# A change to a kernel

A Trainium2 kernel in raw Bass. Each change is traced through the code before it is run; then its result is given, and at the end why.

## The inputs

From the reference program:

~~~python
kernel_name = 'mk_recurrent_d1_jaxref_r8_d03f1b'
_drawn_inputs = setup_inputs
def setup_inputs(seed: int=0):
    np.random.seed(seed)
    _w = jnp.asarray
    def _L0_attn_setup():
        import jax, jax.numpy as jnp
        import numpy as np
        B, SQ, H = (2, 256, 256)
        NH = 16
        HN = H // NH
        key = jax.random.key(seed)
        ks = jax.random.split(key, 6)
        query = jax.random.normal(ks[0], (B, SQ, H), dtype=jnp.float32)
        k_in = jax.random.normal(ks[1], (B, SQ, H), dtype=jnp.float32)
        v_in = jax.random.normal(ks[2], (B, SQ, H), dtype=jnp.float32)
        Wqkv = jax.random.normal(ks[3], (3 * H, H), dtype=jnp.float32) * (1.0 / np.sqrt(H))
        Wproj = jax.random.normal(ks[4], (H, H), dtype=jnp.float32) * (1.0 / np.sqrt(H))
        bproj = jnp.zeros((H,), dtype=jnp.float32)
        return {'query': query, 'key': k_in, 'value': v_in, 'Wqkv': Wqkv, 'Wproj': Wproj, 'bproj': bproj}
    _L0_attn_in = _L0_attn_setup()
    def _L0_ffn_setup():
        import jax, jax.numpy as jnp
        import numpy as np
        L, N, E, H, K = (256, 8, 256, 1024, 8)
        key = jax.random.key(seed)
        ks = jax.random.split(key, 6)
        return {'x': jax.random.normal(ks[0], (L, N, E), dtype=jnp.float32), 'proj1': jax.random.normal(ks[1], (H, E), dtype=jnp.float32) * 0.02, 'proj1_bias': jax.random.normal(ks[2], (H,), dtype=jnp.float32) * 0.02, 'proj2': jax.random.normal(ks[3], (E, H), dtype=jnp.float32) * 0.02, 'proj2_bias': jax.random.normal(ks[4], (E,), dtype=jnp.float32) * 0.02, 'gate_w': jax.random.normal(ks[5], (E, K), dtype=jnp.float32)}
    _L0_ffn_in = _L0_ffn_setup()
    _d = {'L0_attn_query': _L0_attn_in['query'], 'L0_attn_key': _L0_attn_in['key'], 'L0_attn_value': _L0_attn_in['value'], 'L0_attn_Wqkv': _L0_attn_in['Wqkv'], 'L0_attn_Wproj': _L0_attn_in['Wproj'], 'L0_attn_bproj': _L0_attn_in['bproj'], 'L0_ffn_proj1': _L0_ffn_in['proj1'], 'L0_ffn_proj1_bias': _L0_ffn_in['proj1_bias'], 'L0_ffn_proj2': _L0_ffn_in['proj2'], 'L0_ffn_proj2_bias': _L0_ffn_in['proj2_bias'], 'L0_ffn_gate_w': _L0_ffn_in['gate_w']}
    _x0 = _d['L0_attn_query']
    _d['L0_attn_query'] = jax.random.normal(jax.random.fold_in(jax.random.key(seed), 1), (4, 256, 256), dtype=_x0.dtype)
    del _x0
    return _d
def setup_inputs(seed=0):
    import zlib
    import numpy as np
    out = dict(_drawn_inputs(seed))
    spreads = {'L0_attn_bproj': (0.0, 2.0)}
    factors = {'L0_attn_Wqkv': 6.253,
     'L0_attn_Wproj': 6.218,
     'L0_ffn_proj1': 5.661,
     'L0_ffn_proj1_bias': 8.0,
     'L0_ffn_proj2': 4.859,
     'L0_ffn_proj2_bias': 8.0}
    for name, (base, spread) in spreads.items():
        noise = np.random.default_rng([zlib.crc32(name.encode()), seed]).standard_normal(out[name].shape)
        drawn = base * np.exp(spread * noise) if base else spread * noise
        out[name] = jnp.asarray(drawn.astype(out[name].dtype))
    for name, factor in factors.items():
        out[name] = (out[name] * factor).astype(out[name].dtype)
    return out
~~~

## The kernel

This version passes the check below. Parts that the changes do not touch are left out, as marked.

~~~python
import concourse.bass as bass
from concourse import mybir
from contextlib import ExitStack
B, SQ, E = 4, 256, 256
NH, HN = 16, 16
F = 1024
P = 128
TOK = B * SQ
TT = TOK // P
HALF = TOK // 2
KC = E // P
FC = F // P
EPS = 1e-5
SCALE = HN ** -0.5
HP = NH // 2
GROUPS = B * 4
STK = 48
STM = STK + 2
WARM = 5
EARLY = TT // 2
ON_POOL = (2, 3, 4, 5, 6)
BY_ACT = (4, 6)
VW = HN + 1
THIRD = 14
PARTS = {"R1": 2, "RV": 2, "R2": 4}
S_PLAN = [("R1", 0, (3,)), ("R1", 1, (1, 2, 3)), ("R1", 2, (1, 3)), ("R1", 3, (1, 2, 3)), ("RV", 0, (1, 3)),
          ("R2", 0, (0, 2, 3, 5, 6)), ("R2", 1, (0, 1, 3, 5, 7)), ("R1", 4, (1, 3)), ("R1", 5, (1, 3)),
          ("R1", 6, (1, 3)), ("R1", 7, (1, 3))]
EARLY_TANH = {("R2", 0): [("TANH", 0), ("TANH", 1)], ("R1", 5): [("TANH", 2)], ("R1", 6): [("TANH", 3)]}
LATE_ST = [((0, ("S", 29)), (1, ("ST", 0)), (2, ("S", 30)), (3, ("ST", 1)), (4, ("S", 31)), (4, ("ST", 2)), (5, ("ST", 3)),
            (6, ("ST", 4)), (7, ("ST", 5))),
           ((0, ("ST", 6)), (1, ("ST", 7)), (1, ("TANH", 4)), (2, ("ST", 8)), (3, ("ST", 9)), (3, ("TANH", 5)),
            (4, ("ST", 10)), (5, ("ST", 11)), (5, ("GATE", 4)), (6, ("ST", 12)), (7, ("ST", 13)), (7, ("GATE", 5)))]
TOGETHER = [(0, 1, 2), (3, 4, 5), (6,), (7,), (8, 9), (10,), (11,)]
SPOTS = {("F2", 4): (4, 0), ("F2", 5): (5, 0), ("F2", 6): (4, 0), ("F2", 7): (5, 0),
         ("PV", 0): (6, 0), ("PV", 1): (6, 1), ("PV", 2): (7, 0), ("PV", 3): (6, 0), ("PV", 4): (6, 1), ("PV", 5): (7, 0),
         ("PV", 6): (6, 0), ("PV", 7): (6, 0), ("PV", 8): (6, 0), ("PV", 9): (6, 1), ("PV", 10): (6, 0), ("PV", 11): (6, 0),
         ("PV", 12): (7, 0), ("PV", 13): (6, 0), ("PV", 14): (7, 0), ("PV", 15): (0, 0),
         ("PJ", 0): (7, 0), ("PJ", 1): (7, 1), ("PJ", 2): (7, 0), ("PJ", 3): (7, 1), ("PJ", 4): (6, 0), ("PJ", 5): (7, 0),
         ("PJ", 6): (2, 0), ("PJ", 7): (4, 0)}
BESIDE = {("PV", 1): ("PV", 0), ("PV", 4): ("PV", 3), ("PV", 9): ("PV", 8),
          ("PJ", 1): ("PJ", 0), ("PJ", 3): ("PJ", 2)}
LAST = GROUPS - B
CHUNKS = (0, 2, 1, 3)
PAIRS = ([(j, b) for half in range(2) for j in range(2) for b in (2 * half, 2 * half + 1)]
         + [(j, b) for j in range(2, 4) for b in range(B)])
def members(kind, p, *part):
    if kind == "RV":
        return [("V", 1, 0), ("V", 1, 1)]
    return [({"R1": "F1", "R2": "F2"}[kind], n) + (part if kind == "R2" else ()) for n in (2 * p, 2 * p + 1)]
def pieces(kind, p):
    if (kind, p) == ("R2", 2):
        return [(kind, p, turn, part) for parts in ((0, 1, 2), (3,)) for turn in range(2) for part in parts]
    return [(kind, p, turn, part) for turn in range(2) for part in range(PARTS[kind])]
def build_order():
    order = [("XT", 0)] + 2 * [("KEEP", 7)]
    order += [("QA", i, a, b) for a, b in ((0, 0), (1, 0), (0, 1)) for i in (0, 1)]
    order += [("QA", i, a, b) for a, b in ((0, 0), (0, 1)) for i in (2, 3)]
    order += [("XT", 1)] + [("QA", i, 1, 0) for i in (2, 3)]
    order += [("QK", 0, i) for i in CHUNKS]
    order += [("XT", 2), ("V", 0, 0), ("XT", 3), ("V", 0, 1)] + [("QK", 1, i) for i in CHUNKS]
    units = [("S", w) for w in range(2 * GROUPS)]
    for kind, p, behind in S_PLAN:
        for n, piece in enumerate(pieces(kind, p)):
            order.append(piece)
            if n in behind:
                order.append(units.pop(0))
        order += members(kind, p, 3) + EARLY_TANH.get((kind, p), [])
    assert len(units) == 3
    def st(n):
        return [("ST", w) for w in range(n, n + 3)]
    def f2(p, *behind):
        steps = []
        for n, piece in enumerate(pieces("R2", p)):
            steps += [piece] + [step for at, step in behind if at == n]
        return steps + members("R2", p, 3)
    def pv(*groups):
        return [("PV", g) for g in groups]
    def pj(*tiles):
        return [("PJ", u, kc) for u in tiles for kc in range(KC)]
    def fin(*tiles):
        return [("FIN", u) for u in tiles]
    order += f2(2, *LATE_ST[0]) + pv(0, 1, 2) + f2(3, *LATE_ST[1]) + [("TURN", 0, 0)] + pv(3, 4, 5)
    order += st(14) + [("TURN", 1, 0), ("TURN", 0, 1), ("TANH", 6), ("TANH", 7)] + pv(6) + [("GATE", 6), ("GATE", 7)]
    order += st(17) + pj(0, 1) + fin(0, 1) + pv(7) + st(20) + [("TURN", 1, 1)] + pv(8, 9)
    order += st(23) + [("TURN", 0, 2)] + pj(2, 3) + pv(10) + fin(2, 3) + st(26) + pv(11, 12)
    order += st(29) + [("TURN", 1, 2)] + pv(13, 14, 15) + pj(4) + fin(4)
    for j in range(HP // 2):
        order.insert(order.index(("S", 2 * PAIRS.index((j, B - 1)) + 1)) + 1, ("MT", j))
    return order + pj(5) + [("PJ", 6, 0), ("PJ", 7, 0), ("FIN", 5), ("PJ", 6, 1), ("FIN", 6), ("PJ", 7, 1), ("FIN", 7)]
def layer_kernel(nc, x, wqkv, w1, b1, w2, b2, wp, bp, out):
    f32, f32r = mybir.dt.float32, mybir.dt.float32r
    ALU, ACT, AX = mybir.AluOpType, mybir.ActivationFunctionType, mybir.AxisListType
    order = build_order()
    def steps(*kinds):
        return [s for s in order if s[0] in kinds]
    ctx = ExitStack()
    with ctx:
        def sem(name):
            return ctx.enter_context(nc.semaphore(name))
        slab = 53184
        arena = ctx.enter_context(nc.sbuf_tensor("arena", [P, slab], f32))
        base = nc.sbuf_base - slab * 4
        used = [0]
        def at(name, shape, dtype, where=None):
            size = 4
            for n in shape[1:]:
                size *= n
            if where is None:
                where = used[0]
                used[0] += (size + 31) // 32 * 32
                assert used[0] <= slab * 4, (name, used[0])
            return nc.alloc_sbuf_tensor_at(name, shape, dtype, offset=base + where)
        KB = 1024
# ... lines 115 to 122 left out
        PT = at("PT", [P, 4, 2, 2, SQ], f32, stage_at)
        ctxn = at("ctxn", [P, KC, SQ], f32, stage_at + 16 * KB)
        ctxT = at("ctxT", [P, KC, SQ], f32, stage_at + 18 * KB)
        wph = at("wph", [P, KC, E], f32r, stage_at + 20 * KB)
        wpl = at("wpl", [P, KC, E], f32r, stage_at + 22 * KB)
        cTh = at("cTh", [P, 2, KC, SQ], f32r, stage_at + 24 * KB)
        cTl = at("cTl", [P, 2, KC, SQ], f32r, stage_at + 28 * KB)
        qs = at("qs", [P, HP, TOK], f32r)
        ks = at("ks", [P, HP, TOK], f32r)
        xTh_at = used[0]
        xTh = at("xTh", [P, KC, TOK], f32r)
# ... lines 134 to 137 left out
        bg = at("bg", [P, 2, E], f32, xTl_at + 4 * KB)
        ctxT_last = at("ctxT_last", [P, KC, SQ], f32, xTl_at + 6 * KB)
        w1h_at = used[0]
        w1h = at("w1h", [P, KC, F], f32r)
        PT_more = at("PT_more", [P, 2, 2, 2, SQ], f32, w1h_at)
        w1l_at = used[0]
        w1l = at("w1l", [P, KC, F], f32r)
        w1_raw = at("w1_raw", [P, KC, F], f32, w1l_at)
        PT_last = at("PT_last", [P, 2, 2, 2, SQ], f32, w1l_at)
        w2_at = used[0]
        w2s = at("w2s", [P, FC, 2, E], f32r)
# ... lines 149 to 158 left out
        VA = at("VA", [P, TT, NH, VW], f32)
        ident = at("ident", [P, P], f32)
        ones = at("ones", [2, SQ], f32)
        warm = at("warm", [P, HALF // 2], f32, stage_at + 28 * KB)
        cd = at("cd", [P, 3, SQ], f32)
        b1s = at("b1s", [P, FC], f32)
        b2s = at("b2s", [P, E], f32)
# ... lines 166 to 170 left out
        rstd = at("rstd", [P, TT], f32)
        negm = at("negm", [P, HP // 2, 2, 2, B, 2], f32)
        mt = at("mt", [P, HP // 2, 32], f32)
        mm = at("mm", [P, HP // 2, 2, 32], f32r)
        rc = at("rc", [P, 3, SQ // 32], f32)
        bank = ctx.enter_context(nc.psum_tensor("bank", [P, 8, HALF], f32))
        x_in = [sem(f"x_in{b}") for b in range(B)]
# ... lines 178 to 180 left out
        stored = [sem(f"stored{u}") for u in range(TT)]
        ident_set, ident_ready, ones_ready, va_ones, mhalf_set = (
            sem(n) for n in ("ident_set", "ident_ready", "ones_ready", "va_ones", "mhalf_set"))
        wqk_hi, wqk_lo, wv_hi, wv_lo, w1_hi, w1_lo, w2_hi, w2_lo = (
            sem(n) for n in ("wqk_hi", "wqk_lo", "wv_hi", "wv_lo", "w1_hi", "w1_lo", "w2_hi", "w2_lo"))
# ... lines 186 to 191 left out
        stacked = [[sem(f"stacked{h}{q}") for q in range(2)] for h in range(2)]
        ones_rows, turn_made = sem("ones_rows"), sem("turn_made")
        s_made, max_done, st_made, exp_done = sem("s_made"), sem("max_done"), sem("st_made"), sem("exp_done")
        mt_done, m_hi, m_lo = sem("mt_done"), sem("m_hi"), sem("m_lo")
        m_rows = [sem(f"m_rows{j}") for j in range(HP // 2)]
        pv_made, cd_out, rc_done, norm_done, norm_pool = (
            sem(n) for n in ("pv_made", "cd_out", "rc_done", "norm_done", "norm_pool"))
        turned, ct_hi, ct_lo, wp_hi, wp_lo = (sem(n) for n in ("turned", "ct_hi", "ct_lo", "wp_hi", "wp_lo"))
        f2_made, f2_out, b2_half, yh_side, yh_done, yh_part, yh_pool, th_done, gate_done, gate_part, gate_pool, bg_done, xb_done = (
            sem(n) for n in ("f2_made", "f2_out", "b2_half", "yh_side", "yh_done", "yh_part", "yh_pool", "th_done",
                              "gate_done", "gate_part",
                              "gate_pool", "bg_done", "xb_done"))
        pj_made, gated, fin_done, fin_pool = sem("pj_made"), sem("gated"), sem("fin_done"), sem("fin_pool")
        first_f1 = order.index(("R1", 0, 0, 0))
        def banks():
            home, free, taken, turn, count = {}, {}, {}, 0, {}
            def place(n, s):
                nonlocal turn
                kind = s[0]
                late = s[:2] in SPOTS
                if kind == "XT":
                    home[s] = (2 * (s[1] % 2), 2 * (s[1] % 2) + 1)
                elif kind == "S":
                    home[s] = (2 * (s[1] % 2), 2 * (s[1] % 2) + 1)
                elif kind == "ST":
                    slot = s[1] % 2 if s[1] < THIRD else (s[1] - THIRD) % 3
                    home[s] = (2 * slot, 2 * slot + 1)
                elif late:
                    home[s] = (SPOTS[s[:2]][0],)
                else:
                    home[s] = (4 + turn % 4,)
                    turn += 1
                beside = BESIDE.get(s[:2])
                free[s] = list(dict.fromkeys(w for k in home[s] for who, w in taken.get(k, ()) if who != beside))
                whole = kind != "PJ" or s[2] == KC - 1
                if whole:
                    count[kind] = count.get(kind, 0) + 1
                done = {"XT": xt_lo, "QK": qk_lo, "V": v_out, "F1": gelu_done, "F2": yh_done if late else f2_out,
                        "S": max_done, "ST": exp_done, "PV": cd_out, "PJ": gated}[kind]
                for k in home[s]:
                    taken[k] = [e for e in taken.get(k, ()) if e[0] == beside]
                    if whole:
                        value = count[kind] * (KC if kind == "XT" else 1) - (EARLY if kind == "F2" and late else 0)
                        taken[k].append((s[:2], (done, value)))
            for n, s in enumerate(order):
                if s[0] == "QA":
                    home[s] = (4 + s[1],)
                elif s[0] in PARTS:
                    if s[2:] == (0, 0):
                        for one in members(*s[:2], 0):
                            place(n, one)
                elif s[0] in ("XT", "QK", "S", "ST", "PV", "PJ") or s[:2] == ("V", 0):
                    place(n, s)
            return home, free
        home, free = banks()
        def bank_of(*s):
            return bank[:, home[s][0], :]
        def spot(kind, n):
            k, half = SPOTS[kind, n]
            return bank[:, k, half * E:(half + 1) * E]
        def exp_of(w):
            place = w % 8
            return PT[:, place] if place < 4 else PT_more[:, place - 4] if place < 6 else PT_last[:, place - 6]
        def sums_of(u):
            return gate[:, EARLY + 2 * (u % 2):EARLY + 2 * (u % 2) + 2]
        def scores_of(*s):
            return bank[:, home[s][0]:home[s][0] + 2, :].rearrange("p a (q c) -> p a q c", q=2)
        def ctx_of(j):
            return ctxT_last if j == HP // 2 - 1 else ctxT
        def quarter(w, c, q):
            return w[:, c].rearrange("p k (q g r) -> p k q g r", q=2, r=4)[:, :, q]
        def as_loaded(c, q):
            return wqkv_raw[:, c].rearrange("p k (g q r) -> p k g q r", q=2, r=4)[:, :, :, q]
        out_t = out.rearrange("(b p t) e -> p b t e", p=P, t=2)
        def store(engine, queue, u):
            if u in ON_POOL:
                engine.wait_ge(fin_pool, ON_POOL.index(u) + 1)
            else:
                engine.wait_ge(fin_done, u + 1 - len([n for n in ON_POOL if n < u]))
            queue.dma_start(out_t[:, u // 2, u % 2, :], fin[:, u % 4, :]).then_inc(stored[u], 16)
        def halves_of(g):
            kc, odd = divmod(g % B, 2)
            return ctxn[:, kc, :].rearrange("p (c r) -> p c r", r=32)[:, :, HN * odd:HN * (odd + 1)]
        def by_rows(n):
            return cd[:, n, :].rearrange("p (c r) -> p c r", r=32)
        block = ctx.enter_context(nc.Block())
        @block.sync
        def _(sp):
            x_t = x.rearrange("(b p t) e -> p b (t e)", p=P, t=2)
            for b in range(2):
                sp.dma_start(xs[:, 2 * b:2 * b + 2, :], x_t[:, b, :]).then_inc(x_in[b], 16)
            for c in range(2):
                sp.dma_start(wqkv_raw[:, c], wqkv[c]).then_inc(wqkv_in[c], 16)
            for b in range(2, B):
                sp.dma_start(xs[:, 2 * b:2 * b + 2, :], x_t[:, b, :]).then_inc(x_in[b], 16)
            sp.dma_start(wqkv_raw[:, 2], wqkv[2]).then_inc(wqkv_in[2], 16)
            sp.dma_start(w1_raw[:], w1).then_inc(w1_in, 16)
            sp.dma_start(w2_in_place[:, :, 1, :], w2).then_inc(w2_in, 16)
            sp.dma_start(b1s[:], b1).then_inc(bias_in, 16)
            sp.dma_start(b2s[:], b2.to_broadcast([P, E])).then_inc(bias_in, 16)
            sp.dma_start(bps[:], bp.to_broadcast([P, E])).then_inc(bias_in, 16)
            for m in range(4):
                for odd in range(2):
                    row, src = 32 * m + HN * odd, 4 * HN * odd + HN * m
                    sp.dma_start(wps[row:row + HN], wp[src:src + HN]).then_inc(wp_in, 16)
            for q in range(2):
                for h in range(2):
                    cols = slice(h * HALF, (h + 1) * HALF)
                    for i, stack, parts in ((q, qs, (0, 0, 1)), (2 + q, ks, (0, 1, 0))):
                        sp.wait_ge(qk_hi, 4 * h + CHUNKS.index(i) + 1)
                        sp.wait_ge(qk_lo, 4 * h + CHUNKS.index(i) + 1)
                        for n, part in enumerate(parts):
                            for par in range(2):
                                row = 64 * par + n
                                sp.dma_start(stack[row:row + STK:3, 4 * q:4 * q + 4, cols].bitcast(f32),
                                             stage[64 * par:64 * par + 64, h, i, part, :].bitcast(f32)
                                             ).then_inc(stacked[h][q], 16)
            sp.wait_ge(ones_ready, 1)
            for par in range(2):
                sp.dma_start(ks[64 * par + STK:64 * par + STM, :, :].bitcast(f32)
                             .rearrange("p h (b t) -> p (h b) t", t=SQ),
                             ones[0:2, None, :].to_broadcast([2, HP * B, SQ])).then_inc(ones_rows, 16)
            for j in range(HP // 2):
                if j == 2:
                    sp.wait_ge(f1_made, 2 * FC)
                    sp.dma_start(xb[:].rearrange("p (b t) e -> p b (t e)", t=2), x_t).then_inc(x_again, 16)
                sp.wait_ge(m_hi, j + 1)
                sp.wait_ge(m_lo, j + 1)
                for m in range(4):
                    for part in range(2):
                        rows = qs[STK + part:P:64, 2 * j:2 * j + 2, :].rearrange("a h (g t) -> a (h g) t", t=P)
                        sp.dma_start(rows[:, :, 32 * m:32 * m + 32].bitcast(f32),
                                     mm[32 * m:32 * m + 32, j, part, :].bitcast(f32)).then_inc(m_rows[j], 16)
            for u in range(TT):
                if u not in BY_ACT:
                    store(sp, sp, u)
            for u in range(TT):
                sp.wait_ge(stored[u], 16)
        @block.gpsimd
        def _(pool):
            nc.gpsimd.memset(mhalf[:], -0.5).then_inc(mhalf_set, 1)
            nc.gpsimd.memset(ident[:], 0.0).then_inc(ident_set, 1)
            pool.wait_ge(ident_set, 1)
            nc.gpsimd.affine_select(out=ident[:], in_=ident[:], compare_op=ALU.not_equal, fill=1.0, base=0,
                                    pattern=[[-1, P]], channel_multiplier=1).then_inc(ident_ready, 1)
            nc.gpsimd.memset(ones[:], 1.0).then_inc(ones_ready, 1)
            nc.gpsimd.memset(VA[:, :, :, HN:VW], 1.0).then_inc(va_ones, 1)
            def rsqrt(b):
                pool.wait_ge(veps_done, b + 1)
                nc.gpsimd.tensor_tensor(rstd[:, 2 * b:2 * b + 2], veps[:, 2 * b:2 * b + 2],
                                        mhalf[:, 2 * b:2 * b + 2], ALU.pow).then_inc(rstd_done, 1)
            pool.wait_ge(mhalf_set, 1)
            rsqrt(0)
            rsqrt(1)
# ... lines 346 to 361 left out
            def early_sum(u):
                if u == 0:
                    pool.wait_ge(b2_half, 1)
                pool.wait_ge(f2_out, u + 1)
                y = sums_of(u)
                nc.gpsimd.tensor_tensor(y[:, 0], y[:, 0], b2s[:], ALU.add).then_inc(yh_part, 1)
                pool.wait_ge(yh_part, u + 1)
                nc.gpsimd.tensor_tensor(y[:, 0], y[:, 0], y[:, 1], ALU.add).then_inc(yh_pool, 1)
            def early_gate(u):
                y = sums_of(u)
                pool.wait_ge(yh_pool, u + 1)
                pool.wait_ge(th_done, u + 1)
                nc.gpsimd.tensor_tensor(gate[:, u, :], th[:, u % 2, :], y[:, 0], ALU.mult).then_inc(gate_part, 1)
                pool.wait_ge(gate_part, u + 1)
                nc.gpsimd.tensor_tensor(gate[:, u, :], gate[:, u, :], y[:, 0], ALU.add).then_inc(gate_pool, 1)
            def split_maxima(j):
                pool.wait_ge(mt_done, j + 1)
                nc.gpsimd.tensor_copy(mm[:, j, 0, :], mt[:, j, :]).then_inc(m_hi, 1)
                pool.wait_ge(m_hi, j + 1)
                nc.gpsimd.tensor_tensor(mm[:, j, 1, :], mt[:, j, :], mm[:, j, 0, :].bitcast(f32),
                                        ALU.subtract).then_inc(m_lo, 1)
            for n, fs in enumerate((slice(0, 4), slice(4, 8))):
                pool.wait_ge(w2_hi, n + 1)
                nc.gpsimd.tensor_tensor(w2s[:, fs, 1, :], w2_in_place[:, fs, 1, :], w2s[:, fs, 0, :].bitcast(f32),
                                        ALU.subtract).then_inc(w2_lo, 1)
            for n in range(2 * FC):
                if n == FC:
                    for u in range(2):
                        early_sum(u)
                    for u in range(2):
                        early_gate(u)
                    split_maxima(0)
                    split_maxima(1)
                    for u in range(2, 4):
                        early_sum(u)
                pool.wait_ge(h_hi, n + 1)
                nc.gpsimd.tensor_tensor(hTl[:, n % FC, :], hG[:, n % FC, :], hTh[:, n % FC, :].bitcast(f32),
                                        ALU.subtract).then_inc(h_lo, 1)
            for u in range(2, 4):
                early_gate(u)
            pool.wait_ge(wp_hi, 1)
            nc.gpsimd.tensor_tensor(wpl[:], wps[:], wph[:].bitcast(f32), ALU.subtract).then_inc(wp_lo, 1)
            split_maxima(2)
            split_maxima(3)
            pool.wait_ge(x_again, 16)
            pool.wait_ge(bias_in, 48)
            def add_bias(u):
                if u < EARLY:
                    pool.wait_ge(gate_pool, u + 1)
                else:
                    pool.wait_ge(gate_done, u - EARLY + 1)
                if u >= 2:
                    pool.wait_ge(xb_done, u - 1)
                nc.gpsimd.tensor_tensor(bg[:, u % 2, :], gate[:, u, :], bps[:], ALU.mult).then_inc(bg_done, 1)
                pool.wait_ge(bg_done, u + 1)
                nc.gpsimd.tensor_tensor(xb[:, u, :], xb[:, u, :], bg[:, u % 2, :], ALU.add).then_inc(xb_done, 1)
            n_gate = 0
            for s in order[order.index(("ST", 0)):]:
                if s[0] == "TURN":
                    kc, j = s[1:]
# ... lines 422 to 424 left out
                    nc.gpsimd.tensor_copy(cTh[:, j % 2, kc, :], ctxT[:, kc, :]).then_inc(ct_hi, 1)
                if s[0] == "PV" and s[1] >= LAST:
                    n = s[1] - LAST
                    slot = n % 3
                    pool.wait_ge(rc_done, len(TOGETHER) + n + 1)
                    pool.wait_ge(turned, LAST // 2 - KC + n // 2 + 1)
                    nc.gpsimd.tensor_tensor(halves_of(s[1]), by_rows(slot)[:, :, 0:HN],
                                            rc[:, slot, :, None].to_broadcast([P, SQ // 32, HN]),
                                            ALU.mult).then_inc(norm_pool, 1)
                if s[0] == "FIN" and s[1] in ON_POOL:
                    u = s[1]
                    pool.wait_ge(gated, u + 1)
                    pool.wait_ge(xb_done, u + 1)
                    nc.gpsimd.tensor_tensor(fin[:, u % 4, :], fin[:, u % 4, :], xb[:, u, :], ALU.add).then_inc(fin_pool, 1)
                last = 4 if s == ("ST", 0) else s[1] + 1 if s[0] == "GATE" else 0
                while n_gate < last:
                    add_bias(n_gate)
                    n_gate += 1
        @block.scalar
        def _(act):
            act.wait_ge(warm_set, 1)
            nc.scalar.activation(rc[0:1, 0, 0:1], warm[0:1, 0:1], ACT.Gelu)
            def high_wqk(c):
                act.wait_ge(wqkv_in[c], 16)
                for q in range(2):
                    nc.scalar.activation(quarter(wqh, c, q), as_loaded(c, q), ACT.Copy).then_inc(wqk_hi, 1)
            high_wqk(0)
            n_qk = n_v = n_f1 = 0
            for s in order:
                if s[0] == "XT":
                    b = s[1]
                    act.wait_ge(xt_made, b + 1)
                    for kc in range(KC):
                        nc.scalar.activation(xTh[:, kc, b * SQ:(b + 1) * SQ], bank[:, home[("XT", b)][kc], 0:SQ],
                                             ACT.Copy).then_inc(xt_hi, 1)
                    if b == 0:
# ... lines 461 to 463 left out
                elif s[0] == "QK":
                    h, i = s[1:]
                    act.wait_ge(qk_made, n_qk + 1)
                    nc.scalar.activation(stage[:, h, i, 0, :], bank_of(*s), ACT.Copy,
                                         scale=SCALE if i < 2 else 1.0).then_inc(qk_hi, 1)
                    n_qk += 1
                    if n_qk in (2, 4):
# ... lines 471 to 473 left out
                elif s[0] == "V":
                    h, p = s[1:]
                    act.wait_ge(v_made, n_v + 1 if h == 0 else 4)
                    tt = 4 * h + 2 * p
                    nc.scalar.activation(VA[:, tt:tt + 2, :, 0:HN],
# ... lines 479 to 481 left out
                elif s[0] == "F1":
# ... lines 483 to 492 left out
                        act.wait_ge(wp_in, 128)
                        act.wait_ge(stacked[1][0], 192)
                        act.wait_ge(stacked[1][1], 192)
                        nc.scalar.activation(wph[:], wps[:], ACT.Copy).then_inc(wp_hi, 1)
                    act.wait_ge(f1_made, 2 * (n_f1 // 2) + 2)
                    nc.scalar.activation(hG[:, f, :], bank_of(*s), ACT.Gelu,
                                         bias=b1s[:, f:f + 1]).then_inc(gelu_done, 1)
                    n_f1 += 1
                    act.wait_ge(gelu_done, n_f1)
                    nc.scalar.activation(hTh[:, f, :], hG[:, f, :], ACT.Copy).then_inc(h_hi, 1)
                elif s[0] == "ST":
                    w = s[1]
                    act.wait_ge(st_made, w + 1)
                    if w < 4:
                        act.wait_ge(stacked[0][0], 192)
                        act.wait_ge(stacked[0][1], 192)
                    if 4 <= w < 8:
                        act.wait_ge(f1_made, 2 * FC)
                    if w >= 8:
                        act.wait_ge(pv_made, (w - 8) // 2 + 1)
                    nc.scalar.activation(exp_of(w), scores_of(*s), ACT.Exp).then_inc(exp_done, 1)
                elif s[0] == "TANH" and s[1] < EARLY:
                    u = s[1]
                    act.wait_ge(yh_pool, u + 1)
                    if u >= 2:
                        act.wait_ge(gate_part, u - 1)
                    nc.scalar.activation(th[:, u % 2, :], sums_of(u)[:, 0], ACT.Tanh).then_inc(th_done, 1)
                elif s[0] == "TANH":
                    u = s[1]
                    act.wait_ge(yh_done, u - EARLY + 1)
                    if u >= EARLY + 2:
                        act.wait_ge(gate_done, u - EARLY - 1)
                    else:
                        act.wait_ge(gate_pool, u - 1)
                    nc.scalar.activation(th[:, u % 2, :], yh[:, u % 2, :], ACT.Tanh).then_inc(th_done, 1)
                elif s[0] == "F2" and s[1] < EARLY:
                    u = s[1]
                    if u == 0:
                        act.wait_ge(v_made, 4)
                    act.wait_ge(f2_made, 2 * (u // 2) + 2)
                    if u >= 2:
                        act.wait_ge(gate_pool, u - 1)
                    nc.scalar.activation(sums_of(u).rearrange("p a e -> p (a e)"), bank_of("F2", u, 0), ACT.Copy,
# ... lines 536 to 539 left out
        def _(dve):
            def norm_stats(b):
                dve.wait_ge(x_in[b], 16)
                for t in (2 * b, 2 * b + 1):
                    nc.vector.bn_stats(stats[:, t, :], xs[:, t, :]).then_inc(stats_done, 1)
            def norm_eps(b):
                for t in (2 * b, 2 * b + 1):
                    dve.wait_ge(stats_done, t + 1)
                    nc.vector.bn_aggr(mv[:, t, :], stats[:, t, :]).then_inc(mv_done, 1)
                dve.wait_ge(mv_done, 2 * b + 2)
                nc.vector.tensor_scalar_add(veps[:, 2 * b:2 * b + 2], mv[:, 2 * b:2 * b + 2, 1],
                                            EPS).then_inc(veps_done, 1)
            def norm_apply(b):
                dve.wait_ge(rstd_done, b + 1)
                for t in (2 * b, 2 * b + 1):
                    nc.vector.tensor_scalar(xs[:, t, :], xs[:, t, :], mv[:, t, 0:1], rstd[:, t:t + 1],
                                            ALU.subtract, ALU.mult).then_inc(xn_done, 1)
            def turn_back(g):
                j, kc = g // B, g % B // 2
                if g < LAST:
                    dve.wait_ge(norm_done, g + 1)
                else:
                    dve.wait_ge(norm_pool, g - LAST + 1)
                if 1 <= j < HP // 2 - 1:
                    dve.wait_ge(ct_lo, KC * (j - 1) + kc + 1)
                nc.vector.transpose(ctx_of(j)[:, kc, :], ctxn[:, kc, :]).then_inc(turned, 1)
            def finish_gate(u):
                dve.wait_ge(gate_pool, EARLY)
                dve.wait_ge(yh_done, u - EARLY + 1)
                dve.wait_ge(th_done, u + 1)
                nc.vector.scalar_tensor_tensor(gate[:, u, :], th[:, u % 2, :], 1.0, yh[:, u % 2, :],
                                               ALU.add, ALU.mult).then_inc(gate_done, 1)
# ... lines 572 to 581 left out
            n_qk = 0
            for s in order:
                if s[0] == "XT":
                    b = s[1]
                    cols = slice(b * SQ, (b + 1) * SQ)
                    for kc in range(KC):
                        dve.wait_ge(xt_hi, KC * b + kc + 1)
                        nc.vector.tensor_tensor(xTl[:, kc, cols], bank[:, home[("XT", b)][kc], 0:SQ],
                                                xTh[:, kc, cols].bitcast(f32), ALU.subtract).then_inc(xt_lo, 1)
                    if b == 0:
# ... lines 592 to 598 left out
                elif s[0] == "QK":
                    h, i = s[1:]
                    dve.wait_ge(qk_hi, n_qk + 1)
                    nc.vector.scalar_tensor_tensor(stage[:, h, i, 1, :], bank_of(*s),
                                                   SCALE if i < 2 else 1.0, stage[:, h, i, 0, :].bitcast(f32),
                                                   ALU.mult, ALU.subtract).then_inc(qk_lo, 1)
                    n_qk += 1
                    if n_qk == 1:
                        norm_apply(3)
                elif s == ("F1", 4):
                    dve.wait_ge(bias_in, 48)
                    nc.vector.tensor_scalar(b2s[:], b2s[:], 0.5, None, ALU.mult).then_inc(b2_half, 1)
                elif s[0] == "S":
                    j, b = PAIRS[s[1] // 2]
                    dve.wait_ge(s_made, s[1] + 1)
                    nc.vector.tensor_reduce(negm[:, j, :, s[1] % 2, b, :], scores_of(*s),
                                            axis=AX.X, op=ALU.max, negate=True).then_inc(max_done, 1)
                elif s[0] == "MT":
                    j = s[1]
                    dve.wait_ge(max_done, 2 * (PAIRS.index((j, B - 1)) + 1))
                    nc.vector.transpose(mt[:, j, :], negm[:, j].rearrange("p a h b q -> p (a h b q)")).then_inc(mt_done, 1)
                elif s[0] == "PV" and s[1] >= LAST:
                    n = s[1] - LAST
                    slot = n % 3
                    dve.wait_ge(pv_made, s[1] + 1)
                    dve.wait_ge(norm_done, LAST)
                    if n >= 3:
                        dve.wait_ge(norm_pool, n - 2)
                    nc.vector.transpose(cd[:, slot, :], spot("PV", s[1])).then_inc(cd_out, 1)
                    dve.wait_ge(cd_out, s[1] + 1)
                    nc.vector.reciprocal(rc[:, slot, :], by_rows(slot)[:, :, HN]).then_inc(rc_done, 1)
                    if n == 2:
                        turn_back(s[1] - 1)
                elif s[0] == "PV" and s[1] in (t[-1] for t in TOGETHER):
                    turn, groups = next((n, t) for n, t in enumerate(TOGETHER) if t[-1] == s[1])
                    if groups[0] == 0:
                        dve.wait_ge(stacked[1][0], 192)
                        dve.wait_ge(stacked[1][1], 192)
                    else:
                        dve.wait_ge(norm_done, groups[0])
                    for n, g in enumerate(groups):
                        dve.wait_ge(pv_made, g + 2 if BESIDE.get(("PV", g + 1)) == ("PV", g) else g + 1)
                        nc.vector.transpose(cd[:, n, :], spot("PV", g)).then_inc(cd_out, 1)
                    tv = cd[:].rearrange("p n (c r) -> p n c r", r=32)
# ... lines 643 to 645 left out
                    for n, g in enumerate(groups):
# ... lines 647 to 650 left out
                        nc.vector.tensor_tensor(halves_of(g), by_rows(n)[:, :, 0:HN],
                                                rc[:, n, :, None].to_broadcast([P, SQ // 32, HN]),
                                                ALU.mult).then_inc(norm_done, 1)
                        if odd:
                            turn_back(g)
                elif s[0] == "F2" and s[1] >= EARLY:
                    u = s[1]
                    if u == EARLY:
                        dve.wait_ge(b2_half, 1)
                    dve.wait_ge(f2_made, 2 * (u // 2) + 2)
                    if u >= EARLY + 2:
                        dve.wait_ge(gate_done, u - EARLY - 1)
                    else:
                        dve.wait_ge(gate_pool, u - 1)
                    nc.vector.scalar_tensor_tensor(yh[:, u % 2, :], bank_of("F2", u, 0)[:, E:2 * E], 0.5, b2s[:],
                                                   ALU.mult, ALU.add).then_inc(yh_side, 1)
                    dve.wait_ge(yh_side, u - EARLY + 1)
                    nc.vector.scalar_tensor_tensor(yh[:, u % 2, :], bank_of("F2", u, 0)[:, 0:E], 0.5, yh[:, u % 2, :],
                                                   ALU.mult, ALU.add).then_inc(yh_done, 1)
                elif s[0] == "GATE":
                    finish_gate(s[1])
                elif s[0] == "TURN":
                    kc, j = s[1:]
                    dve.wait_ge(ct_hi, KC * j + kc + 1)
                    nc.vector.tensor_tensor(cTl[:, j % 2, kc, :], ctxT[:, kc, :],
                                            cTh[:, j % 2, kc, :].bitcast(f32), ALU.subtract).then_inc(ct_lo, 1)
                elif s[0] == "PJ" and s[2] == KC - 1:
                    u = s[1]
                    dve.wait_ge(pj_made, u + 2 if BESIDE.get(("PJ", u + 1)) == ("PJ", u) else u + 1)
                    if u < EARLY:
                        dve.wait_ge(gate_pool, u + 1)
                    else:
                        dve.wait_ge(gate_done, u - EARLY + 1)
                    if 4 <= u < TT - 1:
                        dve.wait_ge(stored[u - 4], 16)
                    nc.vector.tensor_tensor(fin[:, u % 4, :] if u < TT - 1 else spot("PJ", u), spot("PJ", u),
                                            gate[:, u, :], ALU.mult).then_inc(gated, 1)
                    if u == 4:
                        turn_back(GROUPS - 1)
                elif s[0] == "FIN" and s[1] not in ON_POOL:
                    u = s[1]
                    dve.wait_ge(gated, u + 1)
                    dve.wait_ge(xb_done, u + 1)
                    if u == TT - 1:
                        dve.wait_ge(stored[u - 4], 16)
                    nc.vector.tensor_tensor(fin[:, u % 4, :], fin[:, u % 4, :] if u < TT - 1 else spot("PJ", u),
                                            xb[:, u, :], ALU.add).then_inc(fin_done, 1)
        @block.tensor
        def _(pe):
            def product(dst, lhs, rhs, chunks, first=True, last=True, rhs_hi=None, lhs_lo=None, rhs_lo=None,
                        passes=((0, 0), (1, 0), (0, 1))):
                todo = [(kc, a, b) for a, b in passes for kc in chunks]
                for n, (kc, a, b) in enumerate(todo):
                    if rhs_hi and (a, b) == (0, 0):
                        pe.wait_ge(rhs_hi[0], rhs_hi[1] + kc + 1)
                    if rhs_lo and (a, b) == (0, 1):
# ... lines 707 to 712 left out
            def wait_free(s):
                for done, value in free[s]:
                    pe.wait_ge(done, value)
            def warm_up():
                for _ in range(WARM):
                    nc.tensor.matmul(bank[:, 7, 0:HALF // 2], warm[:, 0:P], warm[:], start=True, stop=True)
            def project(s, at, width, **passes):
                i = s[2]
                cols = slice(at, at + width)
                seen = KC * (cols.stop // SQ - 1)
                return product(bank_of(*s)[:, at % HALF:at % HALF + width],
                               lambda kc, a: (wqh, wql)[a][:, i // 2, kc, (i % 2) * P:(i % 2 + 1) * P],
                               lambda kc, a: (xTh, xTl)[a][:, kc, cols], range(KC),
                               rhs_hi=(xt_hi, seen), lhs_lo=(wqk_lo, i + 1), rhs_lo=(xt_lo, seen), **passes)
# ... lines 727 to 730 left out
            for s in order:
# ... lines 732 to 761 left out
                elif s[0] in PARTS:
# ... lines 763 to 786 left out
                    else:
                        pe.wait_ge(h_lo, FC * (p // 2) + 2 * part + 2)
                        pe.wait_ge(w2_lo, 2)
                        todo = [(fc, low) for fc in (2 * part, 2 * part + 1)
# ... lines 791 to 832 left out
                elif s[0] == "ST":
                    j, b = divmod(s[1] // 2, B)
                    hp = 2 * j + s[1] % 2
                    if b == 0 and s[1] % 2 == 0:
                        pe.wait_ge(m_rows[j], 128)
                        pe.wait_ge(ones_rows, 32)
                    wait_free(s)
                    for kt in range(2):
# ... lines 841 to 880 left out
def kernel(**inputs):
# ... lines 882 to 889 left out
    def chunks(wt):
        return np.ascontiguousarray(wt.reshape(-1, P, wt.shape[1]).transpose(1, 0, 2))
# ... lines 892 to 903 left out
    args = [nc.dram_tensor(n, v.shape, f32, kind="ExternalInput").ap() for n, v in arrays.items()]
    out = nc.dram_tensor("out", (TOK, E), f32, kind="ExternalOutput").ap()
# ... lines 906 to 909 left out
~~~

## The check

Each version is built for the chip and then run in the instruction-level simulator with its race detector on. The run must end, and the outputs must be finite and agree with the reference within bounds. A version can fail by a data race, a semaphore race, a deadlock, NaN or inf, wrong values, a read of memory that it has not written, or a refusal by the build. The simulator fills memory that was never written with NaN and refuses most reads of bytes that still belong to an earlier tile. The race detector takes semaphore waits and drains, with what follows from them, as order. Queue order serves between TensorE's matmuls and transposes, except in the row-tile case below; on another engine it does not order a compute instruction's write after an earlier compute instruction's read, whatever the distance. It also counts as data races, when nothing orders them, two engines on one PSUM bank and 32-partition quadrant, reads included; two matmuls from different row tiles of one tiling mode into one bank and quadrant; and two Pool instructions in which different Q7 cores both read or both write the same 16 partitions, the cores being counted from each operand's start partition. A wait on an engine's compute instruction covers its earlier compute instructions. Most reads of SBUF or PSUM bytes last written under another tensor's name are refused, padding included.

## Change 1, to the kernel above

~~~diff
--- before.py
+++ after.py
@@ -26,11 +26,11 @@
 S_PLAN = [("R1", 0, (3,)), ("R1", 1, (1, 2, 3)), ("R1", 2, (1, 3)), ("R1", 3, (1, 2, 3)), ("RV", 0, (1, 3)),
           ("R2", 0, (0, 2, 3, 5, 6)), ("R2", 1, (0, 1, 3, 5, 7)), ("R1", 4, (1, 3)), ("R1", 5, (1, 3)),
           ("R1", 6, (1, 3)), ("R1", 7, (1, 3))]
-EARLY_TANH = {("R2", 0): [("TANH", 0), ("TANH", 1)], ("R1", 5): [("TANH", 2)], ("R1", 6): [("TANH", 3)]}
-LATE_ST = [((0, ("S", 29)), (1, ("ST", 0)), (2, ("S", 30)), (3, ("ST", 1)), (4, ("S", 31)), (4, ("ST", 2)), (5, ("ST", 3)),
-            (6, ("ST", 4)), (7, ("ST", 5))),
-           ((0, ("ST", 6)), (1, ("ST", 7)), (1, ("TANH", 4)), (2, ("ST", 8)), (3, ("ST", 9)), (3, ("TANH", 5)),
-            (4, ("ST", 10)), (5, ("ST", 11)), (5, ("GATE", 4)), (6, ("ST", 12)), (7, ("ST", 13)), (7, ("GATE", 5)))]
+BEHIND = {("RV", 0): [("MROWS",)], ("R2", 0): [("TANH", 0), ("TANH", 1)], ("R1", 5): [("TANH", 2)], ("R1", 6): [("TANH", 3)]}
+LATE_ST = [((0, ("S", 29)), (1, ("S", 30)), (2, ("S", 31)), (3, ("ST", 4)), (4, ("ST", 5)), (5, ("ST", 6)), (6, ("ST", 7))),
+           ((0, ("ST", 8)), (1, ("ST", 9)), (1, ("TANH", 4)), (2, ("ST", 10)), (3, ("ST", 11)), (3, ("TANH", 5)),
+            (5, ("ST", 12)), (5, ("GATE", 4)), (7, ("ST", 13)), (7, ("GATE", 5)))]
+MID_ST = {2: 0, 4: 1, 6: 2, 7: 3}
 TOGETHER = [(0, 1, 2), (3, 4, 5), (6,), (7,), (8, 9), (10,), (11,)]
 SPOTS = {("F2", 4): (4, 0), ("F2", 5): (5, 0), ("F2", 6): (4, 0), ("F2", 7): (5, 0),
          ("PV", 0): (6, 0), ("PV", 1): (6, 1), ("PV", 2): (7, 0), ("PV", 3): (6, 0), ("PV", 4): (6, 1), ("PV", 5): (7, 0),
@@ -42,7 +42,7 @@
           ("PJ", 1): ("PJ", 0), ("PJ", 3): ("PJ", 2)}
 LAST = GROUPS - B
 CHUNKS = (0, 2, 1, 3)
-PAIRS = ([(j, b) for half in range(2) for j in range(2) for b in (2 * half, 2 * half + 1)]
+PAIRS = ([(0, 0), (0, 1), (1, 0), (0, 2), (0, 3), (1, 1), (1, 2), (1, 3)]
          + [(j, b) for j in range(2, 4) for b in range(B)])
 def members(kind, p, *part):
     if kind == "RV":
@@ -65,7 +65,9 @@
             order.append(piece)
             if n in behind:
                 order.append(units.pop(0))
-        order += members(kind, p, 3) + EARLY_TANH.get((kind, p), [])
+            if (kind, p) == ("R2", 1) and n in MID_ST:
+                order.append(("ST", MID_ST[n]))
+        order += members(kind, p, 3) + BEHIND.get((kind, p), [])
     assert len(units) == 3
     def st(n):
         return [("ST", w) for w in range(n, n + 3)]
@@ -214,7 +216,7 @@
                 elif kind == "S":
                     home[s] = (2 * (s[1] % 2), 2 * (s[1] % 2) + 1)
                 elif kind == "ST":
-                    slot = s[1] % 2 if s[1] < THIRD else (s[1] - THIRD) % 3
+                    slot = 2 if s[1] < 4 else s[1] % 2 if s[1] < THIRD else (s[1] - THIRD) % 3
                     home[s] = (2 * slot, 2 * slot + 1)
                 elif late:
                     home[s] = (SPOTS[s[:2]][0],)
@@ -274,6 +276,14 @@
             return ctxn[:, kc, :].rearrange("p (c r) -> p c r", r=32)[:, :, HN * odd:HN * (odd + 1)]
         def by_rows(n):
             return cd[:, n, :].rearrange("p (c r) -> p c r", r=32)
+        def maxima_rows(engine, queue, j):
+            engine.wait_ge(m_hi, j + 1)
+            engine.wait_ge(m_lo, j + 1)
+            for m in range(4):
+                for part in range(2):
+                    rows = qs[STK + part:P:64, 2 * j:2 * j + 2, :].rearrange("a h (g t) -> a (h g) t", t=P)
+                    queue.dma_start(rows[:, :, 32 * m:32 * m + 32].bitcast(f32),
+                                    mm[32 * m:32 * m + 32, j, part, :].bitcast(f32)).then_inc(m_rows[j], 16)
         block = ctx.enter_context(nc.Block())
         @block.sync
         def _(sp):
@@ -286,6 +296,11 @@
                 sp.dma_start(xs[:, 2 * b:2 * b + 2, :], x_t[:, b, :]).then_inc(x_in[b], 16)
             sp.dma_start(wqkv_raw[:, 2], wqkv[2]).then_inc(wqkv_in[2], 16)
             sp.dma_start(w1_raw[:], w1).then_inc(w1_in, 16)
+            sp.wait_ge(ones_ready, 1)
+            for par in range(2):
+                sp.dma_start(ks[64 * par + STK:64 * par + STM, :, :].bitcast(f32)
+                             .rearrange("p h (b t) -> p (h b) t", t=SQ),
+                             ones[0:2, None, :].to_broadcast([2, HP * B, SQ])).then_inc(ones_rows, 16)
             sp.dma_start(w2_in_place[:, :, 1, :], w2).then_inc(w2_in, 16)
             sp.dma_start(b1s[:], b1).then_inc(bias_in, 16)
             sp.dma_start(b2s[:], b2.to_broadcast([P, E])).then_inc(bias_in, 16)
@@ -306,22 +321,12 @@
                                 sp.dma_start(stack[row:row + STK:3, 4 * q:4 * q + 4, cols].bitcast(f32),
                                              stage[64 * par:64 * par + 64, h, i, part, :].bitcast(f32)
                                              ).then_inc(stacked[h][q], 16)
-            sp.wait_ge(ones_ready, 1)
-            for par in range(2):
-                sp.dma_start(ks[64 * par + STK:64 * par + STM, :, :].bitcast(f32)
-                             .rearrange("p h (b t) -> p (h b) t", t=SQ),
-                             ones[0:2, None, :].to_broadcast([2, HP * B, SQ])).then_inc(ones_rows, 16)
             for j in range(HP // 2):
                 if j == 2:
                     sp.wait_ge(f1_made, 2 * FC)
                     sp.dma_start(xb[:].rearrange("p (b t) e -> p b (t e)", t=2), x_t).then_inc(x_again, 16)
-                sp.wait_ge(m_hi, j + 1)
-                sp.wait_ge(m_lo, j + 1)
-                for m in range(4):
-                    for part in range(2):
-                        rows = qs[STK + part:P:64, 2 * j:2 * j + 2, :].rearrange("a h (g t) -> a (h g) t", t=P)
-                        sp.dma_start(rows[:, :, 32 * m:32 * m + 32].bitcast(f32),
-                                     mm[32 * m:32 * m + 32, j, part, :].bitcast(f32)).then_inc(m_rows[j], 16)
+                if j > 0:
+                    maxima_rows(sp, sp, j)
             for u in range(TT):
                 if u not in BY_ACT:
                     store(sp, sp, u)
@@ -386,11 +391,11 @@
                                         ALU.subtract).then_inc(w2_lo, 1)
             for n in range(2 * FC):
                 if n == FC:
+                    split_maxima(0)
                     for u in range(2):
                         early_sum(u)
                     for u in range(2):
                         early_gate(u)
-                    split_maxima(0)
                     split_maxima(1)
                     for u in range(2, 4):
                         early_sum(u)
@@ -511,6 +516,8 @@
                     if w >= 8:
                         act.wait_ge(pv_made, (w - 8) // 2 + 1)
                     nc.scalar.activation(exp_of(w), scores_of(*s), ACT.Exp).then_inc(exp_done, 1)
+                elif s[0] == "MROWS":
+                    maxima_rows(act, act, 0)
                 elif s[0] == "TANH" and s[1] < EARLY:
                     u = s[1]
                     act.wait_ge(yh_pool, u + 1)
~~~

### Trace

1. Hunks in order.
- `EARLY_TANH` becomes `BEHIND`, with a new one-element step `("MROWS",)` after `("RV", 0)`. `LATE_ST` now carries S 29-31 and ST 4-13. `MID_ST` puts ST 0-3 into `("R2", 1)`.
- `PAIRS`: the first eight become (0,0),(0,1),(1,0),(0,2),(0,3),(1,1),(1,2),(1,3).
- `build_order` inserts `MID_ST` steps and reads `BEHIND`.
- `banks`: ST 0-3 take slot 2, PSUM banks 4 and 5.
- `maxima_rows` is a helper over `mm`, `qs` rows 48/49 and 112/113, and `m_rows[j]`.
- SP: the `ones` DMAs into `ks` move before the w2 load; SP skips j=0 of the maxima rows.
- Pool: `split_maxima(0)` goes ahead of `early_sum(0)`.
- ACT: `MROWS` issues the j=0 rows.

2. Order by hand. S units: R1 0 takes S0; R1 1 S1-3; R1 2 S4,5; R1 3 S6-8; RV 0 S9,10; R2 0 S11-15; R2 1 S16-20; R1 4-7 S21-28. Three remain, so `assert len(units) == 3` holds, and `LATE_ST[0]` places S29-31 at n=0,1,2. ST: 0-3 at n=2,4,6,7 of R2 1; 4-7 at n=3..6 of R2 2; 8-13 at n=0,1,2,3,5,7 of R2 3; then `st(14)`. Each index appears once and in ascending order, so `count["ST"]` equals w+1 and matches `exp_done`.

3. MT placement. `PAIRS.index((0,3))` is 4, so MT 0 follows S9 and waits `max_done` 10. Pairs 0,1,3,4 hold all (0,b), so the 32 columns of `negm[:, 0]` are written. MT 1 follows S15 with `max_done` 16; index 5,6,7 and 2 cover (1,b). MT 2 follows S23, MT 3 S31. `mt_done` counts stay in j order.

4. Bank question: do ST 0-3 land on an open accumulation? The `turn` count: QK and V(0,·) use 10. F1 0,1 get banks 6,7; F1 2,3 get 4,5; F1 4,5 get 6,7; F1 6,7 get 4,5; V(1,·) get 6,7; F2 0,1 get 4,5; F2 2,3 get 6,7. During R2 1 the open groups are F2 2,3 in banks 6,7, so banks 4,5 are disjoint. ST 0 inherits `free` = `(f2_out, 1)`, `(f2_out, 2)`; ST 1 waits `exp_done` 1; ST 2 and ST 3 wait 2 and 3. R1 4 follows at turn 22 and 23, banks 4,5, with `free` = `(exp_done, 4)`. R1 6 is again 4,5, then F2 4,5 by `SPOTS`. The waits come from the same bookkeeping, also covering row tiles against full tiles, since each is ordered through a reader.

5. Later ST banks. ST 4 has slot 0, banks 0,1, last taken by S30 at n=1: `max_done` 31. ST 5 has banks 2,3 after S31: `max_done` 32. ST 4 is issued at n=3, after S31 at n=2, so no S follows on those banks. ST 13 is slot 1, ST 14 slot 0, ST 15 slot 1, ST 16 slot 2 as in the earlier arrangement. Closed.

6. Does the ACT stall at `MROWS` form a cycle? ACT waits `m_hi` 1 and `m_lo` 1. Pool reaches `split_maxima(0)` at n=8, after eight `h_lo`, which need `h_hi` 8; F1 0-7 are all before RV 0 on ACT. It also needs `w2_hi`, whose producer is not printed; it must precede R2 0's results, since PE waits `w2_lo` 2 there, and the ACT steps between `MROWS` and those results are only F2 0, which itself waits `f2_made`. Thus an ACT producer must sit before `MROWS`. The DVE side: MT 0 needs S9, whose banks need `max_done` 8 from DVE. Up to MT 0, DVE needs nothing that ACT produces after `MROWS`. No cycle.

7. R2 1 cycle test. Had `split_maxima(0)` stayed behind `early_gate`, ACT would wait at MROWS while Pool waits `f2_out` 1, a cycle; the moved line `split_maxima(0)` under `if n == FC:` removes it. Next: ACT F2 0,1, TANH 0,1 (`yh_pool` 1,2 from Pool `early_sum`), then ST 0. PE ST 0 waits `m_rows[0]` 128 (8 DMAs of 16, issued by ACT earlier), `ones_rows` 32, `f2_out` 2. PE ST 1 waits ACT's exp 0, which waits `st_made` 1 only, plus `stacked`. After ST 3 ACT takes F2 2,3 and waits `f2_made` 4, which PE makes after ST 3. Pool waits in `early_sum(2)` for `f2_out` 3, and before that `split_maxima(1)` for MT 1 after S15, earlier on DVE. No cycle.

8. `stage` against `PT`. `exp_of(0..3)` is `PT`, 4 slots of 4 KiB at `stage_at`, that is stage half 0. The last readers are the stacking DMAs; ACT waits `stacked[0][0]` and `stacked[0][1]` at 192 for `w < 4`. Those DMAs waited `qk_hi` and `qk_lo`, so the writers of `stage` are ordered too. Twelve DMAs of 16 give 192, the full count, which the Trainium skill's page on DMA bandwidth and descriptors says means the data has landed. SP issues them before any maxima wait. Earlier timing is covered. `PT_more` and `PT_last` (w 4-7) sit behind R1 7 and wait `f1_made` 16.

9. PV reuse. ST 8 and 9 on ACT wait `pv_made` 1, ST 10 and 11 wait 2, ST 12 and 13 wait 3. PV 0-2 stand between f2(2) and f2(3), ahead of ST 8, and use scores up to ST 5, already issued. PV 3-5 need up to ST 11, issued in R2 3. Ordered.

10. The `ones` rows of `ks`. Rows 48,49 and 112,113; the stacking writes rows 0-47 and 64-111 (`row:row + STK:3`). Disjoint. The source is guarded by `ones_ready`, whose Pool prefix waits only on `ident_set`, so SP cannot be held for long. An alias of `ks` could matter, but `ks` is allocated without a `where`, and no saved offset for it is visible; the allocation lines 115-122 are left out.

11. `maxima_rows(act, act, 0)`. Its operands are plain f32 views on both sides, with the partition step in dim 0 (`a`, step 64), as in the SP form. The same Trainium skill page puts plain DMAs on SP or ACT. The semaphore `m_rows[0]` is incremented from ACT only, `m_rows[1..3]` from SP only, and PE waits the full 128. The target rows 48+ of `qs` are outside the 48 rows that S contracts. `mm[:, 0]` is written by Pool before `m_hi` and `m_lo`.

12. Does `("MROWS",)` break any index? Printed chains test `s[0]` first; `s[:2] == ("V", 0)` is safe on a short tuple. The Pool loop begins at ST 0, after MROWS, and still calls `add_bias` 0-3 first, behind `gate_pool`, emitted in program order earlier.

13. New order of S against stacking: S6,7 are now pair (0,2), half 1, where the old order first reached half 1 at S8. Is `stacked[1][0]` waited? The PE code of S (within lines 791-832) is left out. The four semaphores are indexed by half and j pair, and the old list first met the quadrants at S0, S8, S16 and S20, an uneven pattern that suits a wait keyed on (j, b). The printed DVE branch also takes `j, b` from `PAIRS`. Nothing printed shows a miss, and SP can serve the wait: its stacking needs only QK results.

14. Weighing. No fault follows from the printed lines. The riskiest new accesses are ST 0-3 in banks 4,5, closed by the `free` entries `f2_out` 2 and `exp_done` 4, and the ACT wait at MROWS, closed by Pool's earlier `split_maxima(0)`. The remaining exposure is the unseen S wait, which would surface as a data race or as a read of memory not yet written. The forecast is a pass.

Verdict before the run: it passes the check (chance of passing: 84 in 100).

### Result

The version passed the check.

## Why change 1 passed

A near version deadlocked:

~~~text
DeadlockException: Deadlock detected!
simulate(): machine quiescent with 29 timeline(s) still parked — deadlock:
  core 0 I-1704: parked on SemWait { wait: SyncWait { sync_type: semaphore, id: 179, ant_name: Some("f2_out"), wait_mode: sem_ge_imm, wait_value: Some(3), wait_reg: None }, receive_overhead_ns: 12 }
  core 0 I-201: parked on SemWait { wait: SyncWait { sync_type: semaphore, id: 146, ant_name: Some("f1_made"), wait_mode: sem_ge_imm, wait_value: Some(16), wait_reg: None }, receive_overhead_ns: 0 }
[cut]
~~~

From that version to this one:

~~~diff
--- before.py
+++ after.py
@@ -217,5 +217,5 @@
                     home[s] = (2 * (s[1] % 2), 2 * (s[1] % 2) + 1)
                 elif kind == "ST":
-                    slot = 3 if s[1] < 4 else s[1] % 2 if s[1] < THIRD else (s[1] - THIRD) % 3
+                    slot = 2 if s[1] < 4 else s[1] % 2 if s[1] < THIRD else (s[1] - THIRD) % 3
                     home[s] = (2 * slot, 2 * slot + 1)
                 elif late:
~~~

The riskiest new access is ST 0-3: ST 0-2 fall between the pieces of the open `("R2", 1)` groups, and ST 3 after the last piece and S20. QK and V(0, ·) take 10 `turn` values, so F2 0,1 sit at 20,21 in banks 4,5 and F2 2,3 at 22,23 in banks 6,7. With `slot = 2 if s[1] < 4`, ST 0 lands in banks 4,5 and `wait_free` asks for `f2_out` 1 and 2. ACT supplies these before it reaches ST 0, so PE proceeds.

The near version has slot 3, banks 6,7. `place` registered F2 2,3 there at the first piece, with `f2_out` 3 and 4, before ST 0 at n=2. PE must then wait for F2 2 to be drained, but its remaining matmuls stand behind ST 0 on PE. ACT reaches F2 2 only after ST 0-3, and there waits `f2_made` 4. That is a cycle.

The message shows a wait on `f2_out` 3. The instruction's engine is not named: it is likely this PE wait, or Pool's `early_sum(2)`, which asks for the same value. The wait on `f1_made` 16 is likely SP's `sp.wait_ge(f1_made, 2 * FC)`, a follower, since R1 4-7 come later on PE. The rule comes from the code: an in-order engine cannot wait for the drain of a group that it has yet to finish.

On a chip. No chip run of this version is shown, and a pass in the simulator leaves that open.

The trace in hindsight. The forecast was right. Steps 4 and 7 decided it: disjoint banks, and no wait by ST 0-3 on work behind them. Step 4 is false in "R1 4 follows at turn 22 and 23": those values belong to F2 2,3, and F1 8,9 take 24 and 25, still banks 4,5. Step 7 is false in "which PE makes after ST 3": the last piece of `("R2", 1)`, at n=7, stands ahead of S20 and ST 3 in `order`, so the matmuls behind `f2_made` 4 precede ST 3 on PE; the absence of a cycle is unaffected.

Step 13 rested on PE's left-out S code and step 6 on the left-out producer of `w2_hi`. Step 10 left a doubt over lines 115-122. The pass settles all three for this version in the simulator: no race on `stacked`, no cycle at `MROWS`, no clash on the `ones` rows. The cycle that step 7 describes for an unmoved `split_maxima(0)` is not run.

To carry over. When a score tile is slipped between the pieces of an open accumulation group, compute the bank rotation by hand and check that its free-bank wait names only groups whose last matmul precedes it on the TensorE queue and whose drain, on whichever engine, neither stands behind the tile's own reader nor waits for it.
